# A change to a kernel

A Trainium2 kernel in Tile for eight cores. Each change is traced through the code before it is run; then its result is given, and at the end why.

## The inputs

From the reference program:

~~~python
kernel_name = 'mk_adj_preln_d2_adj_512_702b9b'
_drawn_inputs = setup_float32
def setup_float32(seed: int = 0):
    np.random.seed(seed)
    _w = jnp.asarray
    def _rec_inputs():
        import jax
        import jax.numpy as jnp
        _gk = jax.random.key(0)
        x = -0.0002928 + 1 * jax.random.normal(jax.random.fold_in(_gk, 1), (4096, 512), jnp.float32)
        _w = (1.0 + jnp.arange(4096, dtype=jnp.float32)) ** -0.5
        _w = _w / _w.mean()
        _pij = jnp.clip(0.00195312 * _w[:, None] * _w[None, :], 0.0, 1.0)
        _a = jax.random.uniform(jax.random.fold_in(_gk, 2), (4096, 4096)) < _pij
        _af = _a.astype(jnp.float32)
        adj = _af
        return x, adj
    x, adj = _rec_inputs()
    def _L0_gnn_setup():
        import jax, jax.numpy as jnp
        import numpy as np
        N = 8192
        D_IN = 512
        D_OUT = 512
        NEG_BIG = -9000000000000000.0
        key = jax.random.key(0)
        kx, ka, kw, kb, kn, ke = jax.random.split(key, 6)
        x = jax.random.normal(kx, (N, D_IN), dtype=jnp.float32)
        adj = (jax.random.uniform(ka, (N, N)) > 0.9).astype(jnp.float32)
        stdv = 1.0 / np.sqrt(D_OUT)
        weight = jax.random.uniform(kw, (D_IN, D_OUT), minval=-stdv, maxval=stdv, dtype=jnp.float32)
        bias = jax.random.uniform(kb, (D_OUT,), minval=-stdv, maxval=stdv, dtype=jnp.float32)
        node_w = jax.random.uniform(kn, (D_IN, 1), minval=-1.0, maxval=1.0, dtype=jnp.float32)
        stdv_e = 1.0 / np.sqrt(D_IN)
        edge_w = jax.random.uniform(ke, (D_IN, D_IN), minval=-stdv_e, maxval=stdv_e, dtype=jnp.float32)
        return {'x': x, 'adj': adj, 'weight': weight, 'bias': bias, 'node_w': node_w, 'edge_w': edge_w}
    _L0_gnn_all = _L0_gnn_setup()
    _L0_gnn_in = {k: v for k, v in _L0_gnn_all.items() if k in ('weight', 'bias', 'node_w', 'edge_w', )}
    del _L0_gnn_all
    def _L1_gnn_setup():
        import jax, jax.numpy as jnp
        import numpy as np
        key = jax.random.key(0)
        k1, k2, k3 = jax.random.split(key, 3)
        N, D_in, D_out = (8192, 512, 512)
        features = jax.random.normal(k1, (N, D_in), dtype=jnp.float32)
        adj = jax.random.uniform(k2, (N, N), dtype=jnp.float32)
        limit = float(np.sqrt(6.0 / (D_in + D_out)))
        weight = jax.random.uniform(k3, (D_in, D_out), dtype=jnp.float32, minval=-limit, maxval=limit)
        return {'features': features, 'adj': adj, 'weight': weight}
    _L1_gnn_all = _L1_gnn_setup()
    _L1_gnn_in = {k: v for k, v in _L1_gnn_all.items() if k in ('weight', )}
    del _L1_gnn_all
    return {
        "x": x,
        "adj": adj,
        "L0_gnn_weight": _L0_gnn_in["weight"],
        "L0_gnn_bias": _L0_gnn_in["bias"],
        "L0_gnn_node_w": _L0_gnn_in["node_w"],
        "L0_gnn_edge_w": _L0_gnn_in["edge_w"],
        "L1_gnn_weight": _L1_gnn_in["weight"],
    }
def setup_float32(seed=0):
    import zlib
    import numpy as np
    out = dict(_drawn_inputs(seed))
    spreads = {}
    factors = {'L0_gnn_weight': 29.767, 'L0_gnn_node_w': 28.863, 'L0_gnn_edge_w': 35.327}
    for name, (base, spread) in spreads.items():
        noise = np.random.default_rng([zlib.crc32(name.encode()), seed]).standard_normal(out[name].shape)
        drawn = base * np.exp(spread * noise) if base else spread * noise
        out[name] = jnp.asarray(drawn.astype(out[name].dtype))
    for name, factor in factors.items():
        out[name] = (out[name] * factor).astype(out[name].dtype)
    return out
def setup_inputs():
    return {k: jnp.asarray(v).astype(jnp.bfloat16) for k, v in setup_float32(0).items()}
~~~

## The kernel

This version passes the check below.

~~~python
from contextlib import ExitStack
from concourse import mybir
from concourse.libnrt import PhysicalAddress, get_dma_mask_from_physical, logical_to_physical_core_id
BF = mybir.dt.bfloat16
F32 = mybir.dt.float32
I32 = mybir.dt.int32
ALU = mybir.AluOpType
ACT = mybir.ActivationFunctionType
AX = mybir.AxisListType
ALL = [list(range(8))]
def input_shard_spec():
    cores = ("core_a", "core_b", "hbm")
    return {"x": (cores, None), "adj": (cores, None)}
def kernel(tc, ins, outs):
    with ExitStack() as ctx:
        _kernel(ctx, tc, ins, outs[0])
def _kernel(ctx, tc, ins, out):
    nc = tc.nc
    x, adj = ins["x"], ins["adj"]
    w0, b0 = ins["L0_gnn_weight"], ins["L0_gnn_bias"]
    nw, ew, w1 = ins["L0_gnn_node_w"], ins["L0_gnn_edge_w"], ins["L1_gnn_weight"]
    big = ctx.enter_context(tc.sbuf_pool(name="big", bufs=1))
    wk = ctx.enter_context(tc.sbuf_pool(name="wk", bufs=1))
    ps = ctx.enter_context(tc.psum_pool(name="ps", bufs=1))
    ctx.enter_context(tc.manual_schedule(engines=None))
    g1 = [big.tile([128, 2, 8, 512], BF, name=f"g1_{b}") for b in range(2)]
    g2 = [big.tile([128, 8, 512], BF, name=f"g2_{t}") for t in range(4)]
    lg_all = big.tile([128, 8, 4], F32, name="lg_all")
    raw = [big.tile([128, 4, 1024], BF, name=f"raw{t}") for t in range(4)]
    mat = [big.tile([128, 16, 4, 32], F32, name=f"mat{t}") for t in range(4)]
    nat = [m[:].rearrange("p m g i -> p (m g i)").bitcast(BF).rearrange("p (g j) -> p g j", g=4) for m in mat]
    xt = [big.tile([128, 512], BF, name=f"xt{t}") for t in range(4)]
    x1s = [big.tile([128, 512], F32, name=f"x1_{t}") for t in range(4)]
    hhT = [big.tile([128, 4, 128], BF, name=f"hhT{t}") for t in range(4)]
    mks = [big.tile([128, 512], F32, name=f"mk{i}") for i in range(12)]
    nwb = big.tile([128, 512], BF, name="nwb")
    bb = big.tile([128, 512], BF, name="bb")
    idf = big.tile([128, 128], F32, name="idf")
    sel = big.tile([128, 4, 32], F32, name="sel")
    grp = big.tile([128, 4, 2], F32, name="grp")
    ones = big.tile([128, 128], F32, name="ones")
    eps = big.tile([128, 1], F32, name="eps")
    lg = big.tile([128, 4], F32, name="lg")
    att = big.tile([128, 4], F32, name="att")
    nd = big.tile([128, 64], F32, name="nd")
    rsum = [big.tile([128, 4, 2], F32, name=f"rsum{t}") for t in range(4)]
    def piece(t):
        return g1[t // 2][:, t % 2]
    def wload(w, nm, *deps):
        t = wk.tile([128, 2, 2, 512], BF, name=nm, tag="w", bufs=2)
        after(nc.sync.dma_start(out=t[:], in_=w.rearrange("(kb p e) n -> p kb e n", p=128, e=2)), *deps)
        return t
    def after(later, *insts):
        for i in insts:
            tc.add_manual_dep(later.ins, i.ins.name, mybir.DependencyInfo(
                mybir.DependencyClass.Sync, mybir.DependencyReason.DATA), reason="order of use")
        return later
    adjr = adj.rearrange("(b g i e) j -> b e i g j", g=4, i=32, e=2)
    def adj_load(t, gs, *insts):
        for g in gs:
            after(nc.sync.dma_start(out=raw[t][:, g], in_=adjr[t // 2, t % 2][:, g].rearrange("i (q j) -> q i j", q=4)),
                  *insts)
    xr = x.rearrange("(b p e) f -> b e p f", p=128, e=2)
    for t in range(4):
        nc.sync.dma_start(out=xt[t][:], in_=xr[t // 2, t % 2])
        if t == 1:
            ewt = wload(ew, "ewt")
    w0t = wload(w0, "w0t")
    adj_load(0, range(3))
    zero = mks[11]
    nc.vector.memset(zero[:, 0:256], 0.0)
    nc.vector.memset(eps[:], 1e-5)
    nc.scalar.activation(nd[:, 0:1], eps[:], ACT.Sqrt)
    nc.gpsimd.memset(idf[:], 0.0)
    nc.gpsimd.affine_select(out=idf[:], in_=idf[:], compare_op=ALU.not_equal, fill=1.0, base=0,
                            pattern=[[-1, 128]], channel_multiplier=1)
    nc.gpsimd.memset(ones[:], 1.0)
    nc.vector.tensor_reduce(sel[:, 0], idf[:].rearrange("p (q i) -> p i q", q=4), AX.X, ALU.add)
    for q in range(1, 4):
        nc.vector.tensor_copy(sel[:, q], sel[:, 0])
    for b in range(2):
        nc.vector.tensor_reduce(grp[:, :, b], idf[:].rearrange("p (q i) -> p q i", q=4), AX.X, ALU.add)
    warm = ps.tile([128, 512], F32, name="warm", tag="acc", bufs=3)
    for i in range(9):
        nc.tensor.matmul(warm[:], zero[:].bitcast(BF)[:, 0:128], zero[:].bitcast(BF)[:, 0:512], start=True, stop=True)
    def stats(src):
        st = wk.tile([128, 6], F32, name="st", tag="st", bufs=4)
        mv = wk.tile([128, 2], F32, name="mv", tag="mv", bufs=6)
        rs = wk.tile([128, 2], F32, name="rs", tag="rs", bufs=6)
        nc.vector.bn_stats(st[:], src)
        nc.vector.bn_aggr(mv[:], st[:])
        nc.scalar.activation(rs[:, 1:2], mv[:, 1:2], ACT.Sqrt, bias=eps[:], scale=1.0)
        return mv, rs
    def stats_act(src):
        mv = wk.tile([128, 2], F32, name="mv", tag="mv", bufs=6)
        rs = wk.tile([128, 2], F32, name="rs", tag="rs", bufs=6)
        nc.scalar.activation(mks[10][:], src, ACT.Copy, scale=1.0 / 512, accum_out=mv[:, 0:1])
        yield mv, rs
        nc.vector.tensor_scalar(rs[:, 0:1], mv[:, 0:1], -1.0, None, ALU.mult)
        nc.scalar.activation(mks[10][:], src, ACT.Square, bias=rs[:, 0:1], scale=1.0, accum_out=mv[:, 1:2])
        nc.scalar.activation(rs[:, 1:2], mv[:, 1:2], ACT.Sqrt, bias=eps[:], scale=1.0 / 512)
    def normed(src, mv, rs):
        nc.vector.reciprocal(rs[:, 0:1], rs[:, 1:2])
        n = wk.tile([128, 512], BF, name="n", tag="n", bufs=2)
        nc.vector.tensor_scalar(n[:], src, mv[:, 0:1], rs[:, 0:1], ALU.subtract, ALU.mult)
        return n
    def transposed(n):
        pt = ps.tile([128, 2, 128], F32, name="pt", tag="tr", bufs=2)
        for kb in range(2):
            nc.tensor.transpose(pt[:, kb], n[:].bitcast(F32)[:, kb * 128:(kb + 1) * 128], idf[:])
        return pt
    def relu_of(pt):
        hT = wk.tile([128, 512], BF, name="hT", tag="hT", bufs=4)
        nc.vector.tensor_scalar(hT[:], pt[:].rearrange("p a b -> p (a b)").bitcast(BF), 0.0, None, ALU.max)
        return hT[:].rearrange("p (kb i e) -> p kb i e", e=2, kb=2)
    def rows_matmul(hT, w):
        pm = ps.tile([128, 512], F32, name="pm", tag="s", bufs=3)
        for k in range(4):
            nc.tensor.matmul(pm[:], hT[:, k // 2, :, k % 2], w[:, k // 2, k % 2], start=(k == 0), stop=(k == 3))
        o = wk.tile([128, 512], BF, name="o", tag="o", bufs=4)
        return o, nc.scalar.activation(o[:], pm[:], ACT.Copy)
    def send(c, dst, src, sem):
        inc = c.remote_dma_broadcast_einops(dst, src, remote_sem=sem, repeat="R p f -> S p R f")
        c.wait_inc(sem, inc, acquire=[dst])
    def send_chunks(c, dst, src, sem):
        inc = c.remote_dma_broadcast_einops(dst, src, remote_sem=sem, repeat="R (s u) f -> S (R u) s f",
                                            sizes={"u": 16})
        c.wait_inc(sem, inc, acquire=[dst])
    def mask(t, g):
        nc.vector.tensor_scalar(nat[t][:, g], raw[t][:, g], 0.0, -9e15, ALU.is_le, ALU.mult)
    def blocks(ap):
        return ap.bitcast(F32).rearrange("p (r m u) -> p m r u", r=2, u=16)
    def adj_transpose(t, gs=range(4)):
        for g in gs:
            nc.vector.transpose(mat[t][:, :, g], blocks(raw[t][:, g]))
    masked, cmax, mx, nmx = {}, {}, {}, {}
    def slot(t, g, b):
        if t < 2:
            return ((0, 4), (8, 12))[t][b] + g
        return ((0, 4), (8, 0))[t - 2][g // 2] + g % 2 * 2 + b
    def natural(ap, b):
        return ap.rearrange("p (r b f) -> p b r f", r=2, b=2)[:, b]
    def score(t, g, b):
        if t not in cmax:
            cmax[t] = wk.tile([128, 4, 2], F32, name="cmax", tag="cmax", bufs=2)
        k = slot(t, g, b)
        mk = masked[t, g, b] = mks[k][:] if k < 12 else more[k - 12]
        pm = ps.tile([128, 2, 2, 128], F32, name="pm", tag="s", bufs=3)
        for k in range(4):
            for q in range(4):
                nc.tensor.matmul(pm[q * 32:(q + 1) * 32], hhT[t][:, k, g * 32:(g + 1) * 32],
                                 g1[b][:, :, 2 * q:2 * q + 2, k * 128:(k + 1) * 128], start=(k == 0), stop=(k == 3))
        nc.vector.tensor_tensor_reduce(
            mk.rearrange("p (r j e) -> p r j e", r=2, e=2), pm[:].rearrange("p e r j -> p r j e"),
            natural(nat[t][:, g], b).rearrange("p r (j e) -> p r j e", e=2),
            1.0, -3.0e38, ALU.add, ALU.max, cmax[t][:, g, b:b + 1])
    def row_max(t):
        m = wk.tile([128, 4], F32, name="mx", tag="mx", bufs=2)
        nc.vector.tensor_reduce(m[:], cmax[t][:], AX.X, ALU.max, negate=True)
        mx[t] = wk.tile([32, 4, 4], F32, name="mq", tag="mq", bufs=2)
        for q in range(4):
            nc.scalar.activation(mx[t][:, q], m[q * 32:(q + 1) * 32], ACT.Copy)
    def exps(t):
        m = wk.tile([32, 4], F32, name="mr", tag="mr", bufs=2)
        nc.vector.tensor_reduce(m[:], mx[t][:].rearrange("p q g -> p g q"), AX.X, ALU.min)
        nmx[t] = wk.tile([128, 4], F32, name="nmx", tag="nmx", bufs=2)
        for q in range(4):
            nc.scalar.activation(nmx[t][q * 32:(q + 1) * 32], m[:], ACT.Copy)
        for u in range(8):
            b, g = (u // 4, u % 4) if t < 2 else (u % 2, u // 2)
            nc.scalar.activation(natural(nat[t][:, g], b), masked[t, g, b].rearrange("p (r f) -> p r f", r=2),
                                 ACT.Exp, bias=nmx[t][:, g:g + 1], scale=1.0, accum_out=rsum[t][:, g, b:b + 1])
    PT = {}
    accs = {}
    def att_mult(t, gs=range(4)):
        for g in gs:
            nc.gpsimd.tensor_tensor(nat[t][:, g], nat[t][:, g], raw[t][:, g], ALU.mult)
    def att_transpose(t, gs=range(4)):
        if t not in PT:
            PT[t] = wk.tile([128, 16, 4, 32], F32, name="PT", tag="PT", bufs=2)
        for g in gs:
            nc.vector.transpose(PT[t][:, :, g], blocks(nat[t][:, g]))
    def lhs(T, m, e):
        return T[:].bitcast(BF).rearrange("p m g (i e) -> p m e g i", e=2)[:, m, e]
    def attend(t, b, ss=range(8)):
        if b == 0 and ss[0] == 0:
            accs[t] = ps.tile([128, 512], F32, name="acc", tag="acc", bufs=3)
        for s in ss:
            for e in range(2):
                nc.tensor.matmul(accs[t][:], lhs(PT[t], b * 8 + s, e), g2[2 * b + e][:, s],
                                 start=(b == 0 and s == 0 and e == 0), stop=(b == 1 and s == 7 and e == 1))
    lgf = lg_all[:].rearrange("p a b -> p (a b)")
    def node_rows():
        nc.vector.tensor_reduce(nd[:, 4:5], lgf, AX.X, ALU.max)
    def node_max():
        p1 = ps.tile([128, 256], F32, name="p1", tag="tr", bufs=2)
        nc.tensor.transpose(p1[0:1, 0:128], nd[:, 4:5], idf[:])
        nc.vector.tensor_reduce(nd[0:1, 0:1], p1[0:1, 0:128], AX.X, ALU.max, negate=True)
    def node_exp():
        p2 = ps.tile([128, 256], F32, name="p2", tag="tr", bufs=2)
        nc.tensor.matmul(p2[:, 0:1], ones[0:1, :], nd[0:1, 0:1], start=True, stop=True)
        nc.vector.tensor_copy(nd[:, 1:2], p2[:, 0:1])
        nc.scalar.activation(nd[:, 16:48], lgf, ACT.Exp, bias=nd[:, 1:2], scale=1.0, accum_out=nd[:, 2:3])
        nc.scalar.activation(nd[:, 8:12], lg[:], ACT.Exp, bias=nd[:, 1:2], scale=1.0)
    def node_sum():
        p3 = ps.tile([128, 256], F32, name="p3", tag="tr", bufs=2)
        nc.tensor.matmul(p3[:, 0:1], ones[:], nd[:, 2:3], start=True, stop=True)
        nc.vector.reciprocal(nd[:, 3:4], p3[:, 0:1])
        nc.vector.tensor_scalar(att[:], nd[:, 8:12], nd[:, 3:4], None, ALU.mult)
    scl = {}
    def scales(t):
        p4 = ps.tile([128, 2, 128], F32, name="p4", tag="tr", bufs=2)
        nc.tensor.matmul(p4[:, 0, 0:8], sel[:].rearrange("p q i -> p (q i)"), rsum[t][:].rearrange("p g b -> p (g b)"),
                         start=True, stop=True)
        w = wk.tile([128, 12], F32, name="sc", tag="sc", bufs=4)
        nc.vector.tensor_tensor_reduce(w[:, 0:8], p4[:, 0, 0:8], grp[:].rearrange("p g b -> p (g b)"), 1.0, 0.0,
                                       ALU.mult, ALU.add, w[:, 8:9])
        nc.vector.reciprocal(w[:, 9:10], w[:, 8:9])
        nc.vector.tensor_tensor(w[:, 10:11], w[:, 9:10], att[:, t:t + 1], ALU.mult)
        scl[t] = w[:, 10:11]
    h2n, h2T = {}, {}
    st = {}
    def close0(t):
        nc.vector.scalar_tensor_tensor(x1s[t][:], accs[t][:], scl[t], x1s[t][:], ALU.mult, ALU.add)
    def close0_norm(t):
        st[t] = stats(x1s[t][:])
    def close0_normed(t):
        h2n[t] = normed(x1s[t][:], *st[t])
    def close0_transpose(t):
        h2T[t] = relu_of(transposed(h2n[t]))
    def close0_send(t):
        o, _ = rows_matmul(h2T[t], w1t)
        send_chunks(c, piece(t), o[:], c.sems[t])
    def layer1(t, pcs, first, last, tag="acc", cols=slice(0, 512)):
        if first:
            accs[t, cols.start] = ps.tile([128, 512], F32, name="acc", tag=tag, bufs=3)
        acc = accs[t, cols.start][:, 0:cols.stop - cols.start]
        todo = [(pc, s) for pc in pcs for s in range(8)]
        for i, (pc, s) in enumerate(todo):
            nc.tensor.matmul(acc, lhs(mat[t], pc // 2 * 8 + s, pc % 2), piece(pc)[:, s, cols],
                             start=(first and i == 0), stop=(last and i == len(todo) - 1))
    outr = out.rearrange("(c b p e) f -> b e p c f", p=128, e=2, c=8)
    def to_rank0(c, dst, src, sem):
        for arm in tc.SwitchCoreId([mybir.EngineType.Pool], n=128):
            rank = arm.logical % 8
            cores = [logical_to_physical_core_id(arm.logical - rank + r) for r in range(8)]
            to0 = [get_dma_mask_from_physical(k, cores[0]) for k in cores]
            there = PhysicalAddress.from_phys(cores[0])
            c.remote_dma(dst[:, rank], src, remote_sem=sem, dma_engine_mask=to0[rank],
                         pid=there.pnc, routing_id=there.rid)
            if rank == 0:
                c.wait_inc(sem, sum(m.bit_count() for m in to0), acquire=[dst])
    def close1(t, sem, cols=slice(0, 512)):
        n = cols.stop - cols.start
        o = wk.tile([128, 512], BF, name="o", tag="o", bufs=4)
        nc.vector.scalar_tensor_tensor(o[:, 0:n], accs[t, cols.start][:, 0:n], 0.0, x1s[t][:, cols], ALU.max, ALU.add)
        to_rank0(c, g2[t][:, :, cols], o[:, 0:n], sem)
        nc.sync.dma_start(out=outr[t // 2, t % 2][:, :, cols], in_=g2[t][:, :, cols])
    cc = tc.collective(replica_groups=ALL, shared_outs=[g[:] for g in g1 + g2] + [lg_all[:]], sems=9)
    c = cc.__enter__()
    s1 = c.sems
    hTs, ev, sev, sup = [], [], [], []
    def head(t):
        pm = ps.tile([128, 4, 128], F32, name="pm", tag="s", bufs=3)
        for kc in range(4):
            for k in range(4):
                nc.tensor.matmul(pm[:, kc], ewt[:, k // 2, k % 2, kc * 128:(kc + 1) * 128],
                                 hTs[t][:, k // 2, :, k % 2], start=(k == 0), stop=(k == 3))
        ev.append(nc.scalar.activation(hhT[t][:], pm[:], ACT.Copy))
        send(c, piece(t), hhT[t][:].rearrange("p a b -> p (a b)"), s1[t])
    def support(t):
        o, e = rows_matmul(hTs[t], w0t)
        sev.append(e)
        sup.append(o)
    ns, pts = {}, {}
    def normed_transposed(t):
        ns[t] = normed(xt[t][:], *st[t])
        pts[t] = transposed(ns[t])
    on_act = stats_act(xt[1][:])
    st[1] = next(on_act)
    st[0] = stats(xt[0][:])
    next(on_act, None)
    normed_transposed(0)
    normed_transposed(1)
    hTs.append(relu_of(pts[0]))
    hTs.append(relu_of(pts[1]))
    head(0)
    st[2] = stats(xt[2][:])
    head(1)
    support(0)
    normed_transposed(2)
    st[3] = stats(xt[3][:])
    hTs.append(relu_of(pts[2]))
    head(2)
    normed_transposed(3)
    support(1)
    hTs.append(relu_of(pts[3]))
    head(3)
    support(2)
    support(3)
    for t in range(4):
        send_chunks(c, g2[t][:], sup[t][:], s1[4 + t])
    adj_load(0, range(3, 4), ev[1])
    adj_load(1, range(4), ev[1])
    nbs, st0 = [], dict(st)
    for t in range(4):
        mv, rs = st[t]
        nbs.append(wk.tile([128, 1], F32, name="nb", tag="nb", bufs=4))
        nc.vector.scalar_tensor_tensor(nbs[t][:], mv[:, 0:1], -1.0, rs[:, 0:1], ALU.mult, ALU.mult)
    for g in range(4):
        mask(0, g)
    nc.scalar.activation(nd[:, 0:1], eps[:], ACT.Exp)
    after(nc.sync.dma_start(out=nwb[:], in_=nw[:, :].rearrange("k o -> (o k)").unsqueeze(0).to_broadcast([128, 512])),
          ev[3])
    adj_load(2, range(4), ev[3])
    adj_load(3, range(4), sev[3])
    after(nc.sync.dma_start(out=bb[:], in_=b0[:].unsqueeze(0).to_broadcast([128, 512])), sev[3])
    w1t = wload(w1, "w1t", sev[3])
    def logit_rows(t):
        nc.scalar.activation(x1s[t][:], xt[t][:], ACT.Relu, bias=nbs[t][:], scale=st0[t][1][:, 0:1])
    def logits(t):
        nc.vector.tensor_tensor_reduce(x1s[t][:], x1s[t][:], nwb[:], 1.0, 0.0, ALU.mult, ALU.add, lg[:, t:t + 1])
    def bias_rows(t):
        nc.gpsimd.tensor_tensor(x1s[t][:], xt[t][:], bb[:], ALU.add)
    spare = wk.tile([128, 16, 4, 32], F32, name="PT", tag="PT", bufs=2)
    more = [spare[:].rearrange("p m g i -> p (m g i)")[:, k * 512:(k + 1) * 512] for k in range(4)]
    for g in range(4):
        score(0, g, 0)
    for g in range(4):
        mask(1, g)
        score(1, g, 0)
    for t in range(4):
        logit_rows(t)
    for g in range(4):
        score(0, g, 1)
    row_max(0)
    logits(0)
    exps(0)
    for g in range(4):
        score(1, g, 1)
        if g < 3:
            logits(g + 1)
    row_max(1)
    send(c, lg_all[:], lg[:], s1[8])
    cc.__exit__(None, None, None)
    att_mult(0)
    for g in range(4):
        mask(2, g)
        score(2, g, 0)
        if g == 1:
            exps(1)
            att_mult(1)
        score(2, g, 1)
        if g >= 2:
            att_transpose(0, range(g - 2, g - 1))
    row_max(2)
    for g in range(4):
        mask(3, g)
        score(3, g, 0)
        if g == 3:
            node_max()
        score(3, g, 1)
        if g == 0:
            exps(2)
            att_mult(2, range(0, 2))
        if g < 2:
            att_transpose(0, range(g + 2, g + 3))
        if g == 2:
            node_rows()
    row_max(3)
    node_exp()
    cc = tc.collective(replica_groups=ALL, shared_outs=[g[:] for g in g1], sems=4)
    c = cc.__enter__()
    att_transpose(1, range(0, 2))
    exps(3)
    att_mult(2, range(2, 4))
    for t in range(2):
        bias_rows(t)
    att_mult(3)
    for t in range(2, 4):
        bias_rows(t)
    att_transpose(1, range(2, 4))
    attend(0, 0)
    node_sum()
    attend(0, 1)
    scales(0)
    close0(0)
    close0_norm(0)
    att_transpose(2)
    attend(1, 0)
    close0_normed(0)
    attend(1, 1, range(0, 3))
    close0_transpose(0)
    attend(1, 1, range(3, 8))
    scales(1)
    close0(1)
    close0_norm(1)
    close0_send(0)
    att_transpose(3, range(0, 2))
    close0_normed(1)
    att_transpose(3, range(2, 4))
    attend(2, 0, range(0, 6))
    close0_transpose(1)
    adj_transpose(0)
    attend(2, 0, range(6, 8))
    attend(2, 1, range(0, 3))
    close0_send(1)
    scales(2)
    adj_transpose(1)
    attend(2, 1, range(3, 8))
    close0(2)
    close0_norm(2)
    close0_normed(2)
    adj_transpose(2, range(0, 2))
    attend(3, 0)
    close0_transpose(2)
    adj_transpose(2, range(2, 4))
    attend(3, 1, range(0, 3))
    close0_send(2)
    scales(3)
    attend(3, 1, range(3, 8))
    close0(3)
    close0_norm(3)
    close0_normed(3)
    adj_transpose(3, range(0, 2))
    layer1(0, (0, 1), True, False)
    close0_transpose(3)
    layer1(1, (0,), True, False)
    adj_transpose(3, range(2, 4))
    close0_send(3)
    cc.__exit__(None, None, None)
    layer1(1, (1,), False, False)
    layer1(2, (0, 1), True, False, "s")
    cc = tc.collective(replica_groups=ALL, shared_outs=[g[:] for g in g2], sems=5)
    c = cc.__enter__()
    for t in range(3):
        layer1(t, (2, 3), False, True)
        close1(t, c.sems[t])
    for hf in range(2):
        cols = slice(hf * 256, hf * 256 + 256)
        layer1(3, (0, 1, 2, 3), True, True, "s", cols)
        close1(3, c.sems[3 + hf], cols)
    cc.__exit__(None, None, None)
~~~

## The check

Each version is built for the chip and then run in the instruction-level simulator with its race detector on. The run must end, and the outputs must be finite and agree with the reference within bounds. A version can fail by a data race, a semaphore race, a deadlock, NaN or inf, wrong values, a read of memory that it has not written, or a refusal by the build. The simulator fills memory that was never written with NaN and refuses most reads of bytes that still belong to an earlier tile. Tile gives a tile its slot at its first write; tiles of one tag take their slots in the order in which the code first writes them, while other ready work may be reordered; a deadlock over slots is found when the kernel is built.

## Change 1, to the kernel above

~~~diff
--- before.py
+++ after.py
@@ -91,18 +91,20 @@
         nc.vector.bn_aggr(mv[:], st[:])
         nc.scalar.activation(rs[:, 1:2], mv[:, 1:2], ACT.Sqrt, bias=eps[:], scale=1.0)
         return mv, rs
-    def stats_act(src):
+    negated = set()
+    def stats_act(t):
         mv = wk.tile([128, 2], F32, name="mv", tag="mv", bufs=6)
         rs = wk.tile([128, 2], F32, name="rs", tag="rs", bufs=6)
-        nc.scalar.activation(mks[10][:], src, ACT.Copy, scale=1.0 / 512, accum_out=mv[:, 0:1])
+        negated.add(id(mv))
+        nc.scalar.activation(mks[8 + t][:], xt[t][:], ACT.Copy, scale=-1.0 / 512, accum_out=mv[:, 0:1])
         yield mv, rs
-        nc.vector.tensor_scalar(rs[:, 0:1], mv[:, 0:1], -1.0, None, ALU.mult)
-        nc.scalar.activation(mks[10][:], src, ACT.Square, bias=rs[:, 0:1], scale=1.0, accum_out=mv[:, 1:2])
+        nc.scalar.activation(mks[8 + t][:], xt[t][:], ACT.Square, bias=mv[:, 0:1], scale=1.0, accum_out=mv[:, 1:2])
         nc.scalar.activation(rs[:, 1:2], mv[:, 1:2], ACT.Sqrt, bias=eps[:], scale=1.0 / 512)
     def normed(src, mv, rs):
         nc.vector.reciprocal(rs[:, 0:1], rs[:, 1:2])
         n = wk.tile([128, 512], BF, name="n", tag="n", bufs=2)
-        nc.vector.tensor_scalar(n[:], src, mv[:, 0:1], rs[:, 0:1], ALU.subtract, ALU.mult)
+        nc.vector.tensor_scalar(n[:], src, mv[:, 0:1], rs[:, 0:1],
+                                ALU.add if id(mv) in negated else ALU.subtract, ALU.mult)
         return n
     def transposed(n):
         pt = ps.tile([128, 2, 128], F32, name="pt", tag="tr", bufs=2)
@@ -135,9 +137,9 @@
             nc.vector.transpose(mat[t][:, :, g], blocks(raw[t][:, g]))
     masked, cmax, mx, nmx = {}, {}, {}, {}
     def slot(t, g, b):
-        if t < 2:
-            return ((0, 4), (8, 12))[t][b] + g
-        return ((0, 4), (8, 0))[t - 2][g // 2] + g % 2 * 2 + b
+        if t < 3:
+            return ((0, 4), (8, 0), (12, 4))[t][b] + g
+        return (8, 0)[g // 2] + g % 2 * 2 + b
     def natural(ap, b):
         return ap.rearrange("p (r b f) -> p b r f", r=2, b=2)[:, b]
     def score(t, g, b):
@@ -276,20 +278,21 @@
     def normed_transposed(t):
         ns[t] = normed(xt[t][:], *st[t])
         pts[t] = transposed(ns[t])
-    on_act = stats_act(xt[1][:])
-    st[1] = next(on_act)
+    on_act = {t: stats_act(t) for t in (1, 2)}
+    st[1] = next(on_act[1])
     st[0] = stats(xt[0][:])
-    next(on_act, None)
+    next(on_act[1], None)
     normed_transposed(0)
+    st[2] = next(on_act[2])
     normed_transposed(1)
+    next(on_act[2], None)
     hTs.append(relu_of(pts[0]))
     hTs.append(relu_of(pts[1]))
     head(0)
-    st[2] = stats(xt[2][:])
+    st[3] = stats(xt[3][:])
     head(1)
+    normed_transposed(2)
     support(0)
-    normed_transposed(2)
-    st[3] = stats(xt[3][:])
     hTs.append(relu_of(pts[2]))
     head(2)
     normed_transposed(3)
@@ -306,13 +309,13 @@
     for t in range(4):
         mv, rs = st[t]
         nbs.append(wk.tile([128, 1], F32, name="nb", tag="nb", bufs=4))
-        nc.vector.scalar_tensor_tensor(nbs[t][:], mv[:, 0:1], -1.0, rs[:, 0:1], ALU.mult, ALU.mult)
+        nc.vector.scalar_tensor_tensor(nbs[t][:], mv[:, 0:1], 1.0 if id(mv) in negated else -1.0, rs[:, 0:1], ALU.mult, ALU.mult)
     for g in range(4):
         mask(0, g)
     nc.scalar.activation(nd[:, 0:1], eps[:], ACT.Exp)
+    adj_load(2, range(4), ev[1])
     after(nc.sync.dma_start(out=nwb[:], in_=nw[:, :].rearrange("k o -> (o k)").unsqueeze(0).to_broadcast([128, 512])),
           ev[3])
-    adj_load(2, range(4), ev[3])
     adj_load(3, range(4), sev[3])
     after(nc.sync.dma_start(out=bb[:], in_=b0[:].unsqueeze(0).to_broadcast([128, 512])), sev[3])
     w1t = wload(w1, "w1t", sev[3])
@@ -324,18 +327,22 @@
         nc.gpsimd.tensor_tensor(x1s[t][:], xt[t][:], bb[:], ALU.add)
     spare = wk.tile([128, 16, 4, 32], F32, name="PT", tag="PT", bufs=2)
     more = [spare[:].rearrange("p m g i -> p (m g i)")[:, k * 512:(k + 1) * 512] for k in range(4)]
+    for t in range(4):
+        logit_rows(t)
     for g in range(4):
         score(0, g, 0)
     for g in range(4):
         mask(1, g)
         score(1, g, 0)
-    for t in range(4):
-        logit_rows(t)
+    for g in range(3):
+        mask(2, g)
+        score(2, g, 0)
     for g in range(4):
         score(0, g, 1)
     row_max(0)
     logits(0)
     exps(0)
+    att_mult(0, range(0, 2))
     for g in range(4):
         score(1, g, 1)
         if g < 3:
@@ -343,16 +350,14 @@
     row_max(1)
     send(c, lg_all[:], lg[:], s1[8])
     cc.__exit__(None, None, None)
-    att_mult(0)
-    for g in range(4):
-        mask(2, g)
-        score(2, g, 0)
-        if g == 1:
+    att_mult(0, range(2, 4))
+    mask(2, 3)
+    score(2, 3, 0)
+    for g in range(4):
+        score(2, g, 1)
+        if g == 0:
             exps(1)
             att_mult(1)
-        score(2, g, 1)
-        if g >= 2:
-            att_transpose(0, range(g - 2, g - 1))
     row_max(2)
     for g in range(4):
         mask(3, g)
@@ -363,10 +368,9 @@
         if g == 0:
             exps(2)
             att_mult(2, range(0, 2))
-        if g < 2:
-            att_transpose(0, range(g + 2, g + 3))
-        if g == 2:
+        if g == 1:
             node_rows()
+        att_transpose(0, range(g, g + 1))
     row_max(3)
     node_exp()
     cc = tc.collective(replica_groups=ALL, shared_outs=[g[:] for g in g1], sems=4)
@@ -399,15 +403,15 @@
     att_transpose(3, range(0, 2))
     close0_normed(1)
     att_transpose(3, range(2, 4))
-    attend(2, 0, range(0, 6))
+    attend(2, 0)
+    attend(2, 1, range(0, 1))
     close0_transpose(1)
     adj_transpose(0)
-    attend(2, 0, range(6, 8))
-    attend(2, 1, range(0, 3))
+    attend(2, 1, range(1, 4))
     close0_send(1)
     scales(2)
     adj_transpose(1)
-    attend(2, 1, range(3, 8))
+    attend(2, 1, range(4, 8))
     close0(2)
     close0_norm(2)
     close0_normed(2)
~~~

### Trace

1. Hunks in the diff's order.
   - `stats_act(t)`: scratch becomes `mks[8 + t]`, the mean is stored negated in `mv[:, 0:1]`, the Vector negation is gone, and a `negated` set of ids steers `normed`.
   - `slot`: t=1 b=1 moves to 0..3, t=2 gets 12..15 and 4..7, and t=3 keeps its indices.
   - Prologue: tile 2 statistics move to ScalarE, `stats(xt[3][:])` and `normed_transposed(2)` move earlier (tags `mv`, `rs`, `st`, `n`, `tr`).
   - `nbs`: the factor becomes 1.0 or -1.0. `adj_load(2, ...)` now depends on `ev[1]` and precedes the `nwb` load.
   - Score phase: `logit_rows` moves up. `mask(2, g)` and `score(2, g, 0)` for g=0..2 now come before `score(0, g, 1)`. `att_mult(0)` is split (`mks`, `spare`, tags `s` and `cmax`).
   - Second score loop: only `mask(2, 3)` and `score(2, 3, 0)` remain, then the b=1 half, with `exps(1)` at g=0.
   - Third loop: `att_transpose(0, ...)` covers all four g, and `node_rows` is at g=1.
   - `attend(2, ...)` is resplit.

2. Negated mean. Does the arithmetic hold? The Copy with `scale=-1.0 / 512` accumulates -mean into `mv[:, 0:1]`. Square with `bias=mv[:, 0:1]` gives (x-mean)^2, summed into `mv[:, 1:2]`, and Sqrt scales by 1/512. `normed` then uses `ALU.add` followed by a multiply by `rs[:, 0:1]`, which `nc.vector.reciprocal` writes first. `nbs` multiplies -mean by 1.0 and rs. The values agree with the old ones. The bias is now a ScalarE accumulator read by the next ScalarE instruction; the Trainium skill's VectorE page warns that such a same-engine read is stale without a semaphore. Tile tracks the read after write on `mv` and generates that wait, and the kernel's Sqrt of `mv[:, 1:2]` has the same form of dependency.

3. Could `id(mv)` be reused by a later tile object? `st0 = dict(st)` retains all four early `mv` objects, so the `close0_norm` tiles receive other ids and take the subtract branch. The tag `mv` sees four early tiles in six buffers, and `rs` likewise. Nothing blocks there.

4. Prologue order. The generator for t=2 is advanced by `st[2] = next(on_act[2])` and finished by `next(on_act[2], None)` before `normed_transposed(2)`. Tag `n` has two buffers: n2 replaces n0, whose transposes are already issued. Tag `tr` has two: pt2 replaces pt0, which `relu_of(pts[0])` reads earlier in the code, and pt3 follows `relu_of(pts[1])`. Scratch `mks[9]` and `mks[10]` is later overwritten by t=1 b=0 scores in slots 9 and 10, after the statistics in code order.

5. Slots of `mks` and `more`, by hand. Score (1,g,1) writes 0..3, which held (0,g,0); `exps(0)` reads those before that loop. Score (2,g,1) writes 4..7, which held (0,g,1), also consumed by `exps(0)`. Score (3,0,b) writes 8 and 9, held by (1,0,0) and (1,1,0); `exps(1)` is placed at g=0 of the preceding loop. Score (3,2,b) writes 0 and 1, held by (1,0,1) and (1,1,1), again read by `exps(1)`. Score (2,g,0) writes 12..15, so `spare` is first written there, before `PT[0]`. `PT[1]`, third in a tag of two, wants the `spare` slot and comes after `exps(2)`. No value is lost.

6. Adjacency loads. `raw[2]` is its own tile, and the load precedes `mask(2, 0)` in code, so the earlier dependency on `ev[1]` removes no needed wait. `logit_rows` reads `xt`, `nbs` and `rs`, all written above it; `x1s` is rewritten by `logits` and `bias_rows` later.

7. Tag `cmax`. The tile is made on the first score of a t: `cmax[t] = wk.tile([128, 4, 2], F32, name="cmax", tag="cmax", bufs=2)`, and first written by the accumulator operand `cmax[t][:, g, b:b + 1]`. How many are alive at once in the new order? Code order is now: (0,0..3,0) writes `cmax[0]`, slot one; (1,0..3,0) writes `cmax[1]`, slot two; (2,0,0) asks for a third. `cmax[0]` is still to be written by (0,0..3,1) and read by `row_max(0)`; `cmax[1]` is still to be written by (1,0..3,1) and read by `row_max(1)`. All of those stand after (2,0,0) in the code. In the old order score (2,0,0) came after both `row_max(0)` and `row_max(1)`, so two buffers sufficed. The diff does not touch `bufs=2` of this tag.

8. Could the (2,g,0) reductions simply be passed over while (0,g,1) proceeds? In VectorE program order they cannot: the reduction of (2,0,0) stands ahead of the reduction of (0,0,1). Suppose reordering of ready work is allowed. Each score also takes a PSUM tile `pm` of tag `s` with `bufs=3`, first written by its matmuls in code order. After (1,3,0) drains, the next three first writes are (2,0,0), (2,1,0) and (2,2,0), which occupy all three. Each is released only by its `tensor_tensor_reduce`, which writes `cmax[2]` and has no slot. The `pm` of (0,0,1) is fourth and must wait for one of those.

9. The cycle closed: reduction (2,0,0) needs a `cmax` slot; the slot of `cmax[0]` needs the `row_max(0)` reduction; that needs reduction (0,0,1); that needs a `pm` of tag `s`; that needs reduction (2,0,0). The other slot, `cmax[1]`, needs `row_max(1)`, whose scores (1,g,1) come still later in tag `s`. No other release breaks the cycle, so it exists on every schedule that keeps the order of first writes within a tag.

10. Remaining places. `mx`, `mq`, `mr` and `nmx` have two buffers and are written in t order at `row_max` and `exps`, as before. `att_mult(0, range(0, 2))` follows `exps(0)`, and the second half covers 2 and 3. `att_transpose(0, ...)` covers g=0..3 before `attend(0, 0)`. `node_rows` at g=1 precedes `node_max` at g=3. `attend(2, ...)` covers b=0 s=0..7, then b=1 s=0, 1..3 and 4..7, so every product is issued once with start first and stop last.

11. Weighing: the arithmetic, the `mks` reuse and the attend split hold. The third `cmax` tile, asked for while both buffers are still open, is certain on any schedule and is met when slots are assigned, before anything runs. The forecast is a slot deadlock found at the build.

Verdict before the run: it deadlocks (chance of passing: 3 in 100).

### Result

The version deadlocked.

~~~text
concourse.bass_interp.DeadlockException: Deadlock detected!
Tile cmax_552 (needed by I-570, InstCustomDveAnt from kernel.py::155) is waiting for a slot of tag 'cmax' (without tag= or offset=, a tile's tag is its name) of pool 'wk' (bufs=2); all of that tag's slots are held by cmax_401, cmax_475.
Tile pm_609 (needed by I-610, InstMatmult from kernel.py::153) is waiting for a slot of tag 's' of pool 'ps' (bufs=3); all of that tag's slots are held by pm_553, pm_572, pm_591.
If the tiles on a line above must be live at the same time, raise bufs= for their tag or give some of them another tag.
Core 0, ins I-571, InstTensorScalarPtr from kernel.py::132 deadlocked waiting for instruction I-570, InstCustomDveAnt from kernel.py::155 to start in instruction I-571
Core 0, ins I-589, InstCustomDveAnt from kernel.py::155 deadlocked waiting for instruction I-571, InstTensorScalarPtr from kernel.py::132 to complete in instruction I-589
Core 0, ins I-590, InstTensorScalarPtr from kernel.py::132 deadlocked waiting for instruction I-589, InstCustomDveAnt from kernel.py::155 to start in instruction I-590
Core 0, ins I-608, InstCustomDveAnt from kernel.py::155 deadlocked waiting for instruction I-590, InstTensorScalarPtr from kernel.py::132 to complete in instruction I-608
Core 0, ins I-611, InstMatmult from kernel.py::153 deadlocked waiting for instruction I-610, InstMatmult from kernel.py::153 to start in instruction I-611
Core 0, ins I-612, InstMatmult from kernel.py::153 deadlocked waiting for instruction I-610, InstMatmult from kernel.py::153 to start in instruction I-612
Core 0, ins I-613, InstMatmult from kernel.py::153 deadlocked waiting for instruction I-611, Inst
~~~

## Trying a fix

Steps 7 to 9 found it: I-570 is the reduction of score (2,0,0), whose cmax_552 lacks a slot while cmax_401 and cmax_475 stay open; pm_609 of score (0,0,1) waits behind pm_553, pm_572 and pm_591. Three live maxima tiles need three buffers. The message is cut at its end.

~~~diff
--- before.py
+++ after.py
@@ -145,5 +145,5 @@
     def score(t, g, b):
         if t not in cmax:
-            cmax[t] = wk.tile([128, 4, 2], F32, name="cmax", tag="cmax", bufs=2)
+            cmax[t] = wk.tile([128, 4, 2], F32, name="cmax", tag="cmax", bufs=3)
         k = slot(t, g, b)
         mk = masked[t, g, b] = mks[k][:] if k < 12 else more[k - 12]
~~~

With three buffers, reduction (2,0,0) runs and frees its pm tile; cmax[3] reuses the slot of cmax[0] after row_max(0). The extra tile costs 32 bytes per partition, against roughly half a KiB left by a hand total near 207.4 of about 208 KiB. The PT, mks, mx and nmx orders show no second cycle. The remaining risk is a race or value fault that the build deadlock hid. Chance of passing: 89 in 100.

The patched version passed the check.

The pass confirms that a third `cmax` buffer breaks the cycle and that the build finds room for it. It tests the change as a whole, so no single hunk is proven alone, and the patched version was not run on a chip. The patch cures the fault for the check and adds no order. It gives up no overlap and no part of the change, only 32 bytes per partition.

## Why change 1 failed

The deciding rule is in the message: a tile whose tag has every slot held waits until one is freed. That a tag's tiles are first written in code order is the stated Tile behaviour. In the kernel before the change, scoring of t=2 came after both row maxima, so two slots sufficed.

On a chip. The build stops while the instructions are being ordered, so no program exists and nothing reaches a chip.

The trace in hindsight. Steps 7 to 9 decided it and hold. Step 2 is false in part: "read by the next ScalarE instruction" holds in code order for t=2 only. For t=1, `stats(xt[0][:])` places a ScalarE Sqrt between the Copy and the Square. Its conclusion stands, as Tile tracks the dependency on `mv`. The recounts of `mks` slots (t=2 at 12..15 and 4..7, t=3 at 8..11 and 0..3) and of tags `n`, `tr`, `mv` agree with the code. The pass of the patched version shows, for the simulator, that the negated mean, the slot reuse and the resplit `attend(2, ...)` work together.

To carry over. When a change starts work on a further tile index before earlier indices finish, count, for each tag first written in that work, the tiles still awaiting later writes or reads against `bufs`. Then see whether the engine's own order, here VectorE's, or a second tag, here the PSUM tag `s`, stops the work that would free them.
